# A change to a kernel

A Trainium2 kernel in raw Bass. Each change is traced through the code before it is run; then its result is given, and at the end why.

## The inputs

From the reference program:

~~~python
kernel_name = 'mk_adaln_ffn_d2_seqx_r4_42fb34'
~~~

The reference program's inputs, by name, type and shape:

~~~text
x: float32 [4, 512, 512]
fside_BxSxS_0: float32 [4, 512, 512]
cond_512: float32 [4, 128]
L0_cond_w: float32 [512]
L0_cond_u: float32 [512]
L0_ffn_W: float32 [512, 512]
L0_ffn_gate_w: float32 [8, 512]
L0_ffn_A: float32 [8, 16, 512]
L0_ffn_B: float32 [8, 512, 16]
L1_cond_w: float32 [512]
L1_cond_u: float32 [512]
L1_ffn_router_w: float32 [512, 8]
L1_ffn_Wa: float32 [8, 512, 128]
L1_ffn_Wb: float32 [8, 128, 512]
~~~

## The kernel

This version passes the check below. Parts that the changes do not touch are left out, as marked.

~~~python
from contextlib import ExitStack
from math import log
import concourse.bass as bass
from concourse import mybir
F32 = mybir.dt.float32
F32R = mybir.dt.float32r
U32 = mybir.dt.uint32
ALU = mybir.AluOpType
ACT = mybir.ActivationFunctionType
AX = mybir.AxisListType
P = 128
B, T, C = 4, 512, 512
CT = C // P
TT = T // P
NE = 8
# ... lines 16 to 23 left out
SMALL = 10
def build(nc, xT, kT, cond, wu_dram, w_ffn0, gate0, lora_a, lora_b, router1, wa1, wb1, out,
          comb_dram):
    with ExitStack() as ctx:
        def sb(name, shape, dt=F32):
            return ctx.enter_context(nc.sbuf_tensor(name, shape, dt))
        def sem(name):
            return ctx.enter_context(nc.semaphore(name))
        x_sb = sb("x_sb", [P, B * CT * T])
        k_sb = sb("k_sb", [P, CT, T])
        cond0 = sb("cond0", [P, CT, T])
        cond1 = sb("cond1", [P, CT, T])
# ... lines 36 to 49 left out
        sig = sb("sig", [P, 2, T])
        lora_h = sb("lora_h", [P, T])
        sq = sb("sq", [P, T])
        ss = sb("ss", [P, T])
        combT = ss[0:NE, :]
# ... lines 55 to 60 left out
        iota = sb("iota", [P, TT, 2, NE])
        wu = sb("wu", [P, 2, 2, CT])
        dec = sb("dec", [P, B * 2 * CT])
        omd2 = sb("omd2", [P, B * 2 * CT])
        om = sb("om", [P, B * 2 * CT])
        tf = sb("tf", [P, B])
        half = sb("half", [P, B])
# ... lines 68 to 74 stand in the diff
        oh = sb("oh", [P, TT, 2, NE])
        dlt = sb("dlt", [P, TT])
        edl = sb("edl", [P, TT])
        den2 = sb("den2", [P, TT])
        rec2 = sb("rec2", [P, TT])
        wp = sb("wp", [P, TT, 2])
        cw = sb("cw", [P, TT, NE])
        rn = sb("rn", [P, TT])
        acc = ctx.enter_context(nc.psum_tensor("acc", [P, 4, T], F32))
        hb = ctx.enter_context(nc.psum_tensor("hb", [P, 3, T], F32))
# ... lines 85 to 94 stand in the diff
        consts_done, setup_v, setup_a, decay_done = (sem(n) for n in ("consts_done", "setup_v", "setup_a", "decay_done"))
        kc_done, fwd_done, bwd_done, den_done, ratio_done = (sem(n) for n in ("kc_done", "fwd_done", "bwd_done", "den_done", "ratio_done"))
        exp_done, scaled_done, lnd_done, y_done = (sem(n) for n in ("exp_done", "scaled_done", "lnd_done", "y_done"))
# ... lines 98 to 104 stand in the diff
        ffn0_done, acc_read, ct_done, ct_evac = sem("ffn0_done"), sem("acc_read"), sem("ct_done"), sem("ct_evac")
        h_done, hs_done, hi_done, lo_done, exp_out_done = (sem(n) for n in ("h_done", "hs_done", "hi_done", "lo_done", "exp_out_done"))
        ffn1_done = sem("ffn1_done")
# ... lines 108 to 130 stand in the diff
            sp.dma_start(wu[:], wu_dram).then_inc(wu_in, 16)
            for ct in range(CT):
                sp.dma_start(k_sb[:, ct, :], kT[0, ct]).then_inc(k_in[ct], 16)
            sp.dma_start(x_sb[:, 0:CT * T], xT[0]).then_inc(x_in, 16)
            sp.dma_start(wgate[:], gate0).then_inc(wf_in, 16)
            sp.dma_start(wlora_a[:], lora_a).then_inc(wf_in, 16)
# ... lines 137 to 145 stand in the diff
                    sp.dma_start(k_sb[:, ct, :], kT[b, ct]).then_inc(k_in[ct], 16)
            def comb_store(f):
                sp.wait_ge(ct_evac, f + 1)
                sp.dma_start(comb_dram, combT).then_inc(comb_out, 16)
                sp.wait_ge(comb_out, f * 16 + 16)
            def comb_load(f, *experts):
                for e in experts:
                    if e >= 4:
                        sp.wait_ge(hs_done, f * 8 + e - 3)
                    elif f > 0:
                        sp.wait_ge(acc_read, acc_count(f - 1, 1, 0))
                    sp.dma_start(comb[:, e % 4, :], comb_dram[e, :].partition_broadcast(P)).then_inc(comb_in[e % 4], 16)
            def store(f):
# ... lines 159 to 190 stand in the diff
            sp.wait_ge(y_out, 16 * B * CT)
        @block.vector
        def _(dve):
            V = nc.vector
            dve.wait_ge(c_in, 16)
            V.tensor_reduce(tf[:], cond_bc.rearrange("p (b d) -> p b d", b=B), AX.X, ALU.add).then_inc(setup_v, 1)
            V.memset(lntiny[:, 0:1], LN_TINY).then_inc(setup_v, 1)
            V.memset(lntiny[:, 1:2], 0.5 * log(SS_SCALE)).then_inc(setup_v, 1)
            dve.wait_ge(setup_a, 3)
            V.tensor_scalar(half[:], tf[:], 1.0, None, ALU.add).then_inc(setup_v, 1)
            dve.wait_ge(setup_v, 4)
            V.reciprocal(tf[:], half[:]).then_inc(setup_v, 1)
            dve.wait_ge(setup_v, 5)
            V.tensor_scalar(half[:], tf[:], 0.5, 0.5, ALU.mult, ALU.add).then_inc(setup_v, 1)
            V.tensor_scalar(ln_gain[:], tf[:], 0.2, 0.8, ALU.mult, ALU.add).then_inc(setup_v, 1)
            dve.wait_ge(setup_v, 6)
            base = wu[:, 0].rearrange("p l c -> p (l c)")
            for b in range(B):
                V.tensor_scalar(dec[:, b * 8:b * 8 + 8], base, half[:, b:b + 1], None, ALU.mult).then_inc(setup_v, 1)
            dve.wait_ge(setup_v, 11)
            V.tensor_scalar(om[:], dec[:], -1.0, 1.0, ALU.mult, ALU.add).then_inc(setup_v, 1)
            dve.wait_ge(setup_v, 12)
            V.scalar_tensor_tensor(omd2[:], dec[:], 1.0, om[:], ALU.add, ALU.mult).then_inc(decay_done, 1)
# ... lines 214 to 220 stand in the diff
                V.tensor_scalar(eu[:, ct, :], k_sb[:, ct, :], wu[:, 1, l, ct:ct + 1], CLAMP, ALU.add, ALU.min).then_inc(kc_done, 1)
            def forward(tile):
                b, l, ct = tile
                d = col(dec, b, l, ct).broadcast_to([P, T])
                dve.wait_ge(ekv_done, s_of(b, l, ct) + 1)
                for f in (fd, fn):
                    V.tensor_tensor_scan(f[:, ct, :], d, f[:, ct, :], 0.0, ALU.mult, ALU.add).then_inc(fwd_done, 1)
            def backward(tile):
                b, l, ct = tile
                s = s_of(b, l, ct)
                d = col(dec, b, l, ct).broadcast_to([P, T - 1])
                for n, f in enumerate((fd, fn)):
                    dve.wait_ge(scaled_done, s * 2 + (n + 1))
                    back = f[:, ct, 0:T - 1][:, ::-1]
                    V.tensor_tensor_scan(back, d, back, f[:, ct, T - 1:T], ALU.mult, ALU.add).then_inc(bwd_done, 1)
                dve.wait_ge(bwd_done, s * 2 + 1)
                dve.wait_ge(exp_done, s * 2 + 2)
                V.tensor_tensor(fd[:, ct, :], fd[:, ct, :], eu[:, ct, :], ALU.add).then_inc(den_done, 1)
            def ratio(tile):
                b, l, ct = tile
                s = s_of(b, l, ct)
                dve.wait_ge(y_done, s + 1)
                dve.wait_ge(num_done, s + 1)
                if l == 1 and b > 0:
                    dve.wait_ge(c1lo_done, b * 4 + ct - 3)
                    dve.wait_ge(logits_done, group(b - 1, 1) + 1)
                dst = cond1[:, ct, :] if l else fn[:, ct, :]
                V.scalar_tensor_tensor(dst, fd[:, ct, :], 1.0 / DEN_MIN, fn[:, ct, :], ALU.min, ALU.mult).then_inc(ratio_done, 1)
            def cut_x(tile):
                b, l, ct = tile
                if l == 0:
# ... lines 252 to 266 stand in the diff
                n0 = z * SMALL
                def sync_to(n):
                    dve.wait_ge(small, n0 + n)
                dve.wait_ge(logits_done, z + 1)
                if l == 0:
                    V.tensor_copy(lg[:], lgp[0]).then_inc(small, 1)
                else:
                    dve.wait_ge(lnss_done, b + 1)
                    V.tensor_scalar(rn[:], rn[:], log(NORM_MIN ** 2 * SS_SCALE), None, ALU.max).then_inc(ssmax_done, 1)
# ... lines 276 to 282 stand in the diff
                sync_to(2)
                V.tensor_tensor(dlt[:], mx[:, :, 1], mx[:, :, 0], ALU.subtract).then_inc(small, 1)
                for t in range(TT):
                    last = V.max_index(mi[:, t, :], mx[:, t, :], lg[:, t, :])
                last.then_inc(small, 1)
                sync_to(4)
                V.tensor_copy(idxf[:], mi[:, :, 0:2]).then_inc(small, 1)
                dve.wait_ge(edl_done, z + 1)
                V.tensor_scalar(den2[:], edl[:], 1.0, None, ALU.add).then_inc(small, 1)
                sync_to(5)
                dve.wait_ge(consts_done, 3 + NE)
                V.tensor_tensor(oh[:], iota[:], idxf[:].unsqueeze(3).broadcast_to([P, TT, 2, NE]), ALU.is_equal).then_inc(small, 1)
                sync_to(6)
                V.reciprocal(rec2[:], den2[:]).then_inc(small, 1)
# ... lines 297 to 308 left out
            def weigh_lora(b):
                dve.wait_ge(lorah_done, b * 4 + 4)
                dve.wait_ge(wrep_evac, b + 1)
                V.tensor_tensor(lora_h[:], hb[:, 0, :], lora_h[:], ALU.mult).then_inc(lorah_used, 1)
            def residual0(b):
                for o in range(CT):
                    dve.wait_ge(ffn0_done, b * 4 + (o + 1))
                    V.tensor_tensor(x_tile(b, o), acc[:, o, :], x_tile(b, o), ALU.add).then_inc(acc_read, 1)
            def weigh(f, e):
                n = f * 8 + e
                dve.wait_ge(h_done, n + 1)
                dve.wait_ge(comb_in[e % 4], f * 32 + e // 4 * 16 + 16)
                if e >= 2:
                    dve.wait_ge(lo_done, n - 1)
                elif f > 0:
                    dve.wait_ge(acc_read, acc_count(f - 1, 1, 0))
                V.tensor_tensor(hs[:, e % 2, :], hb[:, (e + 2) % 3, :], comb[:, e % 4, :], ALU.mult).then_inc(hs_done, 1)
            def residual1(f):
# ... lines 327 to 387 stand in the diff
            residual0(3)
# ... lines 389 to 395 stand in the diff
            top2(3, 1)
            for e in range(NE):
                weigh(3, e)
            residual1(3)
        @block.scalar
        def _(act):
            A = nc.scalar.activation
            nc.scalar.preload_act_table_set("natural_log_exp_and_others")
            act.wait_ge(wu_in, 16)
            A(wu[:, 0], wu[:, 0], ACT.Exp).then_inc(setup_a, 1)
            act.wait_ge(setup_a, 1)
            A(wu[:, 0], wu[:, 0], ACT.Exp, scale=-1.0).then_inc(setup_a, 1)
            act.wait_ge(setup_v, 1)
            A(tf[:], tf[:], ACT.Exp, scale=-1.0).then_inc(setup_a, 1)
            def exps(tile):
                b, l, ct = tile
                for n, buf in enumerate((fd, eu)):
                    act.wait_ge(kc_done, s_of(b, l, ct) * 2 + (n + 1))
                    A(buf[:, ct, :], buf[:, ct, :], ACT.Exp).then_inc(exp_done, 1)
            def scale(tile):
                b, l, ct = tile
                for n, f in enumerate((fd, fn)):
                    act.wait_ge(fwd_done, s_of(b, l, ct) * 2 + (n + 1))
                    A(f[:, ct, 0:T - 1], f[:, ct, 0:T - 1], ACT.Copy, scale=col(omd2, b, l, ct)).then_inc(scaled_done, 1)
            def log_den(tile):
                b, l, ct = tile
                act.wait_ge(den_done, s_of(b, l, ct) + 1)
                A(fd[:, ct, :], fd[:, ct, :], ACT.Ln, bias=lntiny[:, 0:1]).then_inc(lnd_done, 1)
            def inverse_den(tile):
                b, l, ct = tile
                act.wait_ge(lnd_done, s_of(b, l, ct) + 1)
# ... lines 427 to 433 stand in the diff
                elif step == 1:
                    act.wait_ge(sig_exp, s + 1)
                    A(buf, buf, ACT.Ln, bias=1.0).then_inc(sig_ln, 1)
# ... lines 437 to 459 stand in the diff
            def split_hi(f, ct):
                if f > 0:
                    act.wait_ge(h_done, f * 8)
                act.wait_ge(cond_done[1], f * 4 + ct + 1)
                A(cond1_hi[:, ct, :], cond1[:, ct, :], ACT.Copy).then_inc(c1hi_done, 1)
            def hi_part(f, e):
                n = f * 8 + e
                act.wait_ge(hs_done, n + 1)
                if e >= 2:
                    act.wait_ge(exp_out_done, f * 7 + e - 1)
                elif f > 0:
                    act.wait_ge(acc_read, acc_count(f - 1, 1, 0))
                A(hs_hi[:, e % 2, :], hs[:, e % 2, :], ACT.Copy).then_inc(hi_done, 1)
            def gates1(b):
                act.wait_ge(logits_done, group(b, 1) + 1)
                A(rn[:], ssp, ACT.Ln, scale=SS_SCALE, bias=lntiny[:, 0:1]).then_inc(lnss_done, 1)
                act.wait_ge(ssmax_done, b + 1)
                A(rn[:], rn[:], ACT.Exp, scale=-0.5, bias=lntiny[:, 1:2]).then_inc(rn_done, 1)
                edl_step(b, 1)
            def evac_combT(f):
# ... lines 480 to 488 stand in the diff
            act.wait_ge(decay_done, 1)
# ... lines 490 to 544 stand in the diff
            evac_combT(2)
# ... lines 546 to 552 stand in the diff
                split_hi(3, ct)
            gates1(3)
            evac_combT(3)
            for e in range(NE):
                hi_part(3, e)
        @block.gpsimd
        def _(pool):
            G = nc.gpsimd
            G.memset(ident[:], 0.0).then_inc(consts_done, 1)
            pool.wait_ge(consts_done, 1)
            G.affine_select(out=ident[:], in_=ident[:], compare_op=ALU.not_equal, fill=1.0, base=0,
                            pattern=[[-1, P]], channel_multiplier=1).then_inc(consts_done, 1)
            G.memset(ones[:], 1.0).then_inc(consts_done, 1)
            for e in range(NE):
                G.memset(iota[:, :, :, e:e + 1], float(e)).then_inc(consts_done, 1)
# ... lines 568 to 576 stand in the diff
                b, l, ct = tile
                s = s_of(b, l, ct)
                pool.wait_ge(den_done, s + 1)
                G.tensor_tensor(eu[:, ct, :], eu[:, ct, :], k_sb[:, ct, :], ALU.mult).then_inc(g_done, 1)
                pool.wait_ge(g_done, s + 1)
# ... lines 582 to 601 stand in the diff
            def lo_part(f, e):
# ... lines 603 to 680 stand in the diff
                split_lo(3, ct)
            for e in range(NE):
                lo_part(3, e)
        @block.tensor
        def _(pe):
            MM = nc.tensor.matmul
# ... lines 687 to 699 stand in the diff
            def lora_in(b, k):
                MM(hb[:, 0, :], wlora_a[:, k, :], cond0[:, k, :], start=k == 0, stop=k == CT - 1).then_inc(lorah_done, 1)
            def gate0_logits(b, t, k, start):
# ... lines 703 to 706 left out
            def ffn0_tile(b, k, gates):
                for o in range(CT):
                    gates(o)
                    if k == 0 and b > 0:
                        pe.wait_ge(acc_read, acc_before(b, 0, o))
                    mm = MM(acc[:, o, :], wffn[:, k, o * P:(o + 1) * P], cond0[:, k, :], start=k == 0, stop=False)
                mm.then_inc(cond0_used, 1)
            def ffn0_arriving(b):
                for k in range(CT):
                    pe.wait_ge(cond_done[0], b * 4 + k + 1)
                    lora_in(b, k)
                    ffn0_tile(b, k, lambda t: gate0_logits(b, t, k, k == 0 and t == 0))
            def ffn0_gates_first(b):
                pe.wait_ge(cond_done[0], b * 4 + 4)
                for k in range(CT):
                    lora_in(b, k)
                def gates(t):
                    for k in range(CT):
                        gate0_logits(b, t, k, k == 0)
                ffn0_tile(b, 0, gates)
            def lora_weights(b):
                pe.wait_ge(cw_done, group(b, 0) + 1)
                for t in range(TT):
                    mm = MM(hb[:, 1, t * P:(t + 1) * P], lora_h[:, t * P:(t + 1) * P], ident[:], start=True, stop=True)
                mm.then_inc(wrep_done, 1)
            def lora_out(b):
                pe.wait_ge(lorah_used, b + 1)
                for o in range(CT):
# ... lines 735 to 741 stand in the diff
                mm.then_inc(ct_done, 1)
            def hidden(f, e):
                if e == 2:
# ... lines 745 to 751 left out
            def expert_out(f, e):
                pe.wait_ge(lo_done, f * 8 + (e + 1))
                for o in range(CT):
                    if e == 0:
                        pe.wait_ge(acc_read, acc_before(f, 1, o))
                    for n, (w, h) in enumerate(((wb_hi, hs_hi), (wb_hi, hs_lo), (wb_lo, hs_hi))):
                        mm = MM(acc[:, o, :], w[:, e, o * P:(o + 1) * P], h[:, e % 2, :], start=e == 0 and n == 0,
                                stop=e == NE - 1 and n == 2)
                    if e == NE - 1:
                        mm.then_inc(ffn1_done, 1)
                if e < NE - 1:
# ... lines 763 to 769 stand in the diff
                for e in range(NE):
                    if e + 2 < NE:
                        hidden(f, e + 2)
# ... lines 773 to 786 stand in the diff
                router1_step(b - 1)
                ffn0_tile(b, 2, no_gates)
                lora_weights(b)
                ffn0_tile(b, 3, no_gates)
                turn_comb(b - 1)
                lora_out(b)
# ... lines 793 to 798 left out
_SHAPES = {
    "xT": (B, P, CT, T), "kT": (B, CT, P, T), "cond": (1, B * P), "wu": (P, 2, 2, CT), "w_ffn0": (P, CT, C),
# ... lines 801 to 836 left out
~~~

## The check

Each version is built for the chip and then run in the instruction-level simulator with its race detector on. The run must end, and the outputs must be finite and agree with the reference within bounds. A version can fail by a data race, a semaphore race, a deadlock, NaN or inf, wrong values, a read of memory that it has not written, or a refusal by the build. The simulator fills memory that was never written with NaN and refuses most reads of bytes that still belong to an earlier tile. The race detector takes semaphore waits and drains, with what follows from them, as order. Queue order serves between TensorE's matmuls and transposes, except in the row-tile case below; on another engine it does not order a compute instruction's write after an earlier compute instruction's read, whatever the distance. It also counts as data races, when nothing orders them, two engines on one PSUM bank and 32-partition quadrant, reads included; two matmuls from different row tiles of one tiling mode into one bank and quadrant; and two Pool instructions in which different Q7 cores both read or both write the same 16 partitions, the cores being counted from each operand's start partition. A wait on an engine's compute instruction covers its earlier compute instructions. Most reads of SBUF or PSUM bytes last written under another tensor's name are refused, padding included.

## Change 1, to the kernel above

~~~diff
--- before.py
+++ after.py
@@ -68,7 +68,6 @@
         ln_gain = sb("ln_gain", [P, B])
         lntiny = sb("lntiny", [P, 2])
         lg = sb("lg", [P, TT, NE])
-        mx_ready = sb("mx_ready", [P, 1])
         mx = sb("mx", [P, TT, 8])
         mi = sb("mi", [P, TT, 8], U32)
         idxf = sb("idxf", [P, TT, 2])
@@ -85,10 +84,11 @@
         mis = ctx.enter_context(nc.psum_tensor("mis", [P, T], F32))
         lgp = [mis[:, 0:32].rearrange("p (t e) -> p t e", t=TT), mis[:, 32:64].rearrange("p (t e) -> p t e", t=TT)]
         ssp = mis[:, 64:64 + TT]
-        stage = x_sb[:, 2 * CT * T:4 * CT * T]
+        HALF = NE * C // 2
+        stage = [x_sb[:, i * HALF:(i + 1) * HALF] for i in (2, 3, 1, 2)]
         cond_bc = comb[:, 0, :]
         x_in, c_in, wu_in, wf_in, wg_in = sem("x_in"), sem("c_in"), sem("wu_in"), sem("wf_in"), sem("wg_in")
-        raw_in = sem("raw_in")
+        raw_in = [sem(f"raw_in{i}") for i in range(4)]
         k_in = [sem(f"k_in{i}") for i in range(CT)]
         comb_in = [sem(f"comb_in{i}") for i in range(4)]
         comb_out, y_out = sem("comb_out"), sem("y_out")
@@ -98,7 +98,7 @@
         ekv_done, g_done, num_done = sem("ekv_done"), sem("g_done"), sem("num_done")
         xc_done, sig_exp, sig_ln, sig_done = (sem(n) for n in ("xc_done", "sig_exp", "sig_ln", "sig_done"))
         cond_done = [sem("cond0_done"), sem("cond1_done")]
-        sq_steps, ss_done = sem("sq_steps"), sem("ss_done")
+        squared, sq_added = sem("squared"), sem("sq_added")
         logits_done, small, edl_done, cw_done = sem("logits_done"), sem("small"), sem("edl_done"), sem("cw_done")
         lnss_done, ssmax_done, rn_done = sem("lnss_done"), sem("ssmax_done"), sem("rn_done")
         lorah_done, cond0_used, wrep_done, wrep_evac, lorah_used = sem("lorah_done"), sem("cond0_used"), sem("wrep_done"), sem("wrep_evac"), sem("lorah_used")
@@ -108,23 +108,32 @@
         c1hi_done, c1lo_done = sem("c1hi_done"), sem("c1lo_done")
         whi_done, wlo_done = sem("whi_done"), sem("wlo_done")
         block = ctx.enter_context(nc.Block())
-        GROUPS = [(0, 0), (1, 0), (0, 1), (2, 0), (1, 1), (3, 0), (2, 1), (3, 1)]
+        GROUPS = [(0, 0), (0, 1), (1, 0), (2, 0), (1, 1), (3, 0), (2, 1), (3, 1)]
+        WKV = [(0, 0), (0, 1), (1, 0), (1, 1), (2, 0), (3, 0), (2, 1), (3, 1)]
+        K_KEPT = [(0, 1), (1, 1)]
+        K_LOADS = [g for g in WKV if g not in K_KEPT]
+        RUNS = [WKV[0:5], WKV[5:7], WKV[7:8]]
         def group(b, l):
             return GROUPS.index((b, l))
         def s_of(b, l, ct):
+            return WKV.index((b, l)) * CT + ct
+        def sig_of(b, l, ct):
             return group(b, l) * CT + ct
-        ACC = [(0, 0), (1, 0), (0, 1), (2, 0), (1, 1), (3, 0), (2, 1), (3, 1)]
+        def k_count(b, l):
+            return 16 * (K_LOADS.index((b, 0 if (b, l) in K_KEPT else l)) + 1)
         def acc_count(b, l, o):
-            return ACC.index((b, l)) * CT + o + 1
+            return group(b, l) * CT + o + 1
         def acc_before(b, l, o):
             return acc_count(b, l, o) - CT
         def x_tile(b, ct):
             return x_sb[:, (b * CT + ct) * T:(b * CT + ct + 1) * T]
         def col(t, b, l, ct):
             return t[:, b * 8 + l * 4 + ct:b * 8 + l * 4 + ct + 1]
-        def tiles_of(b):
-            groups = [[(0, 0), (1, 0), (0, 1)], [(2, 0), (1, 1)], [(3, 0), (2, 1)], [(3, 1)]][b]
-            return [(bb, l, ct) for bb, l in groups for ct in range(CT)]
+        TILES = [[(b, l, ct) for b, l in run for ct in range(CT)] for run in RUNS]
+        def tile_at(run, n):
+            return TILES[run][n] if 0 <= n < len(TILES[run]) else None
+        def sig_apart(tile):
+            return tile[:2] in K_KEPT
         @block.sync
         def _(sp):
             sp.dma_start(cond_bc, cond.partition_broadcast(P)).then_inc(c_in, 16)
@@ -137,9 +146,12 @@
             sp.dma_start(wffn[:], w_ffn0).then_inc(wf_in, 16)
             sp.dma_start(wlora_b[:], lora_b).then_inc(wf_in, 16)
             sp.dma_start(wrouter[:], router1).then_inc(wf_in, 16)
-            sp.wait_ge(x_in, 16)
-            sp.dma_start(x_sb[:, CT * T:2 * CT * T], xT[1]).then_inc(x_in, 16)
-            sp.dma_start(stage, wa1).then_inc(raw_in, 16)
+            sp.dma_start(stage[0], wa1[:, 0:HALF]).then_inc(raw_in[0], 16)
+            sp.dma_start(stage[1], wa1[:, HALF:]).then_inc(raw_in[1], 16)
+            sp.dma_start(stage[2], wb1[:, 0:HALF]).then_inc(raw_in[2], 16)
+            def x_load(b):
+                sp.wait_ge(x_in, 16 * b)
+                sp.dma_start(x_sb[:, b * CT * T:(b + 1) * CT * T], xT[b]).then_inc(x_in, 16)
             def k_load(b, l, *cts):
                 for ct in cts:
                     sp.wait_ge(g_done, s_of(b, l, ct) - 3)
@@ -159,32 +171,33 @@
                 for o in range(CT):
                     sp.wait_ge(acc_read, acc_count(f, 1, o))
                     sp.dma_start(out[f, :, o, :], x_tile(f, o)).then_inc(y_out, 16)
-            k_load(1, 0, 0, 1, 2, 3)
-            k_load(0, 1, 0, 1)
-            sp.wait_ge(wlo_done, 1)
-            sp.dma_start(stage, wb1).then_inc(raw_in, 16)
-            k_load(0, 1, 2, 3)
             sp.wait_ge(wlo_done, 2)
-            for n in (2, 3):
-                sp.wait_ge(x_in, 16 * n)
-                sp.dma_start(x_sb[:, n * CT * T:(n + 1) * CT * T], xT[n]).then_inc(x_in, 16)
-            for b in range(1, B):
-                if b + 1 < B:
-                    k_load(b + 1, 0, 0, 1, 2, 3)
-                else:
-                    k_load(b, 1, 0, 1, 2, 3)
-                comb_store(b - 1)
-                comb_load(b - 1, 0, 1, 2, 3)
-                if b + 1 < B:
-                    k_load(b, 1, 0, 1)
-                    comb_load(b - 1, 4)
-                    k_load(b, 1, 2)
-                    comb_load(b - 1, 5)
-                    k_load(b, 1, 3)
-                    comb_load(b - 1, 6, 7)
-                else:
-                    comb_load(b - 1, 4, 5, 6, 7)
-                store(b - 1)
+            sp.dma_start(stage[3], wb1[:, HALF:]).then_inc(raw_in[3], 16)
+            k_load(1, 0, 0)
+            sp.wait_ge(wlo_done, 6)
+            x_load(1)
+            k_load(1, 0, 1, 2, 3)
+            sp.wait_ge(wlo_done, 8)
+            x_load(2)
+            x_load(3)
+            comb_store(0)
+            comb_load(0, *range(NE))
+            k_load(2, 0, 0, 1, 2, 3)
+            store(0)
+            k_load(3, 0, 0, 1, 2, 3)
+            comb_store(1)
+            comb_load(1, 0, 1, 2, 3)
+            k_load(2, 1, 0, 1)
+            comb_load(1, 4)
+            k_load(2, 1, 2)
+            comb_load(1, 5)
+            k_load(2, 1, 3)
+            comb_load(1, 6, 7)
+            store(1)
+            k_load(3, 1, 0, 1, 2, 3)
+            comb_store(2)
+            comb_load(2, *range(NE))
+            store(2)
             comb_store(B - 1)
             comb_load(B - 1, *range(NE))
             store(B - 1)
@@ -214,7 +227,7 @@
             dve.wait_ge(decay_done, 1)
             def cut(tile):
                 b, l, ct = tile
-                dve.wait_ge(k_in[ct], group(b, l) * 16 + 16)
+                dve.wait_ge(k_in[ct], k_count(b, l))
                 if (b, l) != (0, 0):
                     dve.wait_ge(ratio_done, s_of(b, l, ct) - 3)
                 V.tensor_scalar(fd[:, ct, :], k_sb[:, ct, :], CLAMP, None, ALU.min).then_inc(kc_done, 1)
@@ -252,15 +265,14 @@
                     dve.wait_ge(x_in, b * 16 + 16)
                 else:
                     dve.wait_ge(acc_read, acc_count(b, 0, ct))
-                s = s_of(b, l, ct)
+                s = sig_of(b, l, ct)
                 if s >= 2:
                     pb, pl = GROUPS[(s - 2) // CT]
                     dve.wait_ge(cond_done[pl], pb * CT + (s - 2) % CT + 1)
                 V.tensor_scalar(sig[:, ct % 2, :], x_tile(b, ct), X_MIN, None, ALU.max).then_inc(xc_done, 1)
             def condition1(b, ct):
-                s = s_of(b, 1, ct)
-                dve.wait_ge(sig_done, s + 1)
-                dve.wait_ge(ratio_done, s + 1)
+                dve.wait_ge(sig_done, sig_of(b, 1, ct) + 1)
+                dve.wait_ge(ratio_done, s_of(b, 1, ct) + 1)
                 V.tensor_tensor(cond1[:, ct, :], cond1[:, ct, :], sig[:, ct % 2, :], ALU.mult).then_inc(cond_done[1], 1)
             def top2(b, l):
                 z = group(b, l)
@@ -276,7 +288,6 @@
                     dve.wait_ge(rn_done, b + 1)
                     V.tensor_tensor(lg[:], lgp[1], rn[:].unsqueeze(2).broadcast_to([P, TT, NE]), ALU.mult).then_inc(small, 1)
                 sync_to(1)
-                V.memset(mx_ready[:], 0.0)
                 for t in range(TT):
                     last = V.max(mx[:, t, :], lg[:, t, :])
                 last.then_inc(small, 1)
@@ -327,61 +338,69 @@
                 for o in range(CT):
                     dve.wait_ge(ffn1_done, f * 4 + (o + 1))
                     V.tensor_tensor(x_tile(f, o), acc[:, o, :], x_tile(f, o), ALU.add).then_inc(acc_read, 1)
-            def tick(n, b):
-                tiles = tiles_of(b)
-                if 0 <= n + 1 < len(tiles):
-                    cut(tiles[n + 1])
-                if 0 <= n < len(tiles):
-                    forward(tiles[n])
-                if 0 <= n - 1 < len(tiles):
-                    cut_x(tiles[n - 1])
-                    backward(tiles[n - 1])
-                if 0 <= n - 2 < len(tiles):
-                    ratio(tiles[n - 2])
-                    if tiles[n - 2][1] == 1:
-                        condition1(tiles[n - 2][0], tiles[n - 2][2])
-            for n in range(-1, 6):
-                tick(n, 0)
+            def tick(n, run):
+                to_cut, to_scan, to_return, to_divide = (tile_at(run, n + i) for i in (1, 0, -1, -2))
+                if to_cut:
+                    cut(to_cut)
+                if to_scan:
+                    forward(to_scan)
+                if to_return:
+                    if not sig_apart(to_return):
+                        cut_x(to_return)
+                    backward(to_return)
+                if to_divide:
+                    ratio(to_divide)
+                    if to_divide[1] == 1 and not sig_apart(to_divide):
+                        condition1(to_divide[0], to_divide[2])
+            def ticks(run, first, end):
+                for n in range(first, end):
+                    tick(n, run)
+            def late_condition(b):
+                for o in range(CT):
+                    dve.wait_ge(ffn0_done, b * 4 + (o + 1))
+                    V.tensor_tensor(x_tile(b, o), acc[:, o, :], x_tile(b, o), ALU.add).then_inc(acc_read, 1)
+                    if o >= 2:
+                        condition1(b, o - 2)
+                    cut_x((b, 1, o))
+                condition1(b, 2)
+                condition1(b, 3)
+            ticks(0, -1, 7)
             top2(0, 0)
-            tick(6, 0)
+            ticks(0, 7, 8)
             weigh_lora(0)
-            tick(7, 0)
-            residual0(0)
-            for n in range(8, 12):
-                tick(n, 0)
-            top2(1, 0)
-            tick(12, 0)
-            weigh_lora(1)
-            tick(13, 0)
-            residual0(1)
+            ticks(0, 8, 9)
+            late_condition(0)
+            ticks(0, 9, 10)
             top2(0, 1)
-            for n in range(-1, 2):
-                tick(n, 1)
+            ticks(0, 10, 11)
             weigh(0, 0)
             weigh(0, 1)
-            for n in range(2, 8):
-                tick(n, 1)
-                weigh(0, n)
-            tick(8, 1)
+            for n in range(11, 17):
+                tick(n, 0)
+                weigh(0, n - 9)
+            ticks(0, 17, 18)
             residual1(0)
-            tick(9, 1)
-            tick(-1, 2)
-            tick(0, 2)
+            ticks(0, 18, 19)
+            top2(1, 0)
+            ticks(0, 19, 20)
+            weigh_lora(1)
+            ticks(0, 20, 22)
+            late_condition(1)
+            ticks(1, -1, 1)
             top2(2, 0)
-            tick(1, 2)
+            ticks(1, 1, 2)
             top2(1, 1)
             weigh_lora(2)
-            tick(2, 2)
+            ticks(1, 2, 3)
             residual0(2)
             weigh(1, 0)
             weigh(1, 1)
             for n in range(2, 8):
-                tick(n + 1, 2)
+                tick(n + 1, 1)
                 weigh(1, n)
-            tick(9, 2)
+            tick(9, 1)
             residual1(1)
-            tick(-1, 3)
-            tick(0, 3)
+            ticks(2, -1, 1)
             top2(3, 0)
             top2(2, 1)
             weigh_lora(3)
@@ -389,7 +408,7 @@
             weigh(2, 0)
             weigh(2, 1)
             for n in range(1, 6):
-                tick(n, 3)
+                tick(n, 2)
                 weigh(2, n + 1)
             weigh(2, 7)
             residual1(2)
@@ -427,7 +446,7 @@
                 A(fd[:, ct, :], fd[:, ct, :], ACT.Exp, scale=-1.0).then_inc(y_done, 1)
             def sigmoid(tile, step):
                 b, l, ct = tile
-                s, buf = s_of(b, l, ct), sig[:, ct % 2, :]
+                s, buf = sig_of(b, l, ct), sig[:, ct % 2, :]
                 if step == 0:
                     act.wait_ge(xc_done, s + 1)
                     A(buf, buf, ACT.Exp, scale=-1.0).then_inc(sig_exp, 1)
@@ -437,23 +456,26 @@
                 else:
                     act.wait_ge(sig_ln, s + 1)
                     A(buf, buf, ACT.Exp, scale=-1.0, bias=ln_gain[:, b:b + 1]).then_inc(sig_done, 1)
-            def tick(n, b):
-                tiles = tiles_of(b)
-                if 0 <= n + 1 < len(tiles):
-                    exps(tiles[n + 1])
-                with_sig = 0 <= n - 1 < len(tiles)
-                if with_sig:
-                    sigmoid(tiles[n - 1], 0)
-                if 0 <= n < len(tiles):
-                    scale(tiles[n])
-                if with_sig:
-                    sigmoid(tiles[n - 1], 1)
-                if 0 <= n - 1 < len(tiles):
-                    log_den(tiles[n - 1])
-                if with_sig:
-                    sigmoid(tiles[n - 1], 2)
-                if 0 <= n - 1 < len(tiles):
-                    inverse_den(tiles[n - 1])
+            def tick(n, run):
+                to_cut, to_scan, to_return = (tile_at(run, n + i) for i in (1, 0, -1))
+                to_sig = None if to_return is None or sig_apart(to_return) else to_return
+                if to_cut:
+                    exps(to_cut)
+                if to_sig:
+                    sigmoid(to_sig, 0)
+                if to_scan:
+                    scale(to_scan)
+                if to_sig:
+                    sigmoid(to_sig, 1)
+                if to_return:
+                    log_den(to_return)
+                if to_sig:
+                    sigmoid(to_sig, 2)
+                if to_return:
+                    inverse_den(to_return)
+            def ticks(run, first, end):
+                for n in range(first, end):
+                    tick(n, run)
             def edl_step(b, l):
                 act.wait_ge(small, group(b, l) * SMALL + 3)
                 A(edl[:], dlt[:], ACT.Exp).then_inc(edl_done, 1)
@@ -480,9 +502,20 @@
                 act.wait_ge(ct_done, f + 1)
                 A(combT, hb[0:NE, 1, :], ACT.Copy).then_inc(ct_evac, 1)
             def weights_hi(which, c):
-                act.wait_ge(raw_in, 16 * (which + 1))
+                act.wait_ge(raw_in[which * 2 + c // 2], 16)
                 hi = (wa_hi[:].rearrange("p e k r -> p (e k r)"), wb_hi[:].rearrange("p e o -> p (e o)"))[which]
-                A(hi[:, c * 1024:(c + 1) * 1024], stage[:, c * 1024:(c + 1) * 1024], ACT.Copy).then_inc(whi_done, 1)
+                raw = stage[which * 2 + c // 2][:, c % 2 * 1024:(c % 2 + 1) * 1024]
+                A(hi[:, c * 1024:(c + 1) * 1024], raw, ACT.Copy).then_inc(whi_done, 1)
+            def square(b, ct):
+                act.wait_ge(cond_done[1], b * 4 + ct + 1)
+                if ct == 0:
+                    if b > 0:
+                        act.wait_ge(comb_out, b * 16)
+                    A(ss[:], cond1[:, ct, :], ACT.Square).then_inc(squared, 1)
+                    return
+                if ct > 1:
+                    act.wait_ge(sq_added, b * 3 + (ct - 1))
+                A(sq[:], cond1[:, ct, :], ACT.Square).then_inc(squared, 1)
             act.wait_ge(setup_v, 7)
             A(ln_gain[:], ln_gain[:], ACT.Ln).then_inc(setup_a, 1)
             act.wait_ge(setup_a, 4)
@@ -490,55 +523,63 @@
             def wrep_to_sbuf(b):
                 act.wait_ge(wrep_done, b + 1)
                 A(lora_h[:], hb[:, 1, :], ACT.Copy).then_inc(wrep_evac, 1)
-            for n in range(-1, 6):
+            def late_sigmoids(b):
+                for ct in (0, 2):
+                    for step in range(3):
+                        sigmoid((b, 1, ct), step)
+                        sigmoid((b, 1, ct + 1), step)
+            for n in range(-1, 9):
                 tick(n, 0)
-                if n >= 2:
-                    weights_hi(0, n - 2)
-            edl_step(0, 0)
-            tick(6, 0)
-            wrep_to_sbuf(0)
-            tick(7, 0)
-            for n in range(8, 12):
-                tick(n, 0)
-                weights_hi(1, n - 8)
-            edl_step(1, 0)
-            tick(12, 0)
-            wrep_to_sbuf(1)
-            tick(13, 0)
+                if n == 6:
+                    edl_step(0, 0)
+                if n == 7:
+                    wrep_to_sbuf(0)
+                if n >= 1:
+                    weights_hi((n - 1) // 4, (n - 1) % 4)
+            late_sigmoids(0)
             for ct in range(CT):
+                square(0, ct)
                 split_hi(0, ct)
+            ticks(0, 9, 10)
             gates1(0)
-            tick(-1, 1)
+            ticks(0, 10, 11)
             evac_combT(0)
-            tick(0, 1)
-            tick(1, 1)
             hi_part(0, 0)
             hi_part(0, 1)
-            for n in range(2, 8):
-                tick(n, 1)
-                hi_part(0, n)
-            tick(8, 1)
-            tick(9, 1)
-            tick(-1, 2)
+            for n in range(11, 17):
+                tick(n, 0)
+                hi_part(0, n - 9)
+            ticks(0, 17, 19)
+            edl_step(1, 0)
+            ticks(0, 19, 20)
+            wrep_to_sbuf(1)
+            ticks(0, 20, 22)
+            late_sigmoids(1)
+            for ct in range(CT):
+                square(1, ct)
+            tick(-1, 1)
             for ct in range(CT):
                 split_hi(1, ct)
-            tick(0, 2)
+            tick(0, 1)
             edl_step(2, 0)
-            tick(1, 2)
+            tick(1, 1)
             gates1(1)
             wrep_to_sbuf(2)
-            tick(2, 2)
+            tick(2, 1)
             evac_combT(1)
             hi_part(1, 0)
             hi_part(1, 1)
             for n in range(2, 8):
-                tick(n + 1, 2)
+                tick(n + 1, 1)
                 hi_part(1, n)
-            tick(9, 2)
-            tick(-1, 3)
+                if n >= 5:
+                    square(2, n - 5)
+            tick(9, 1)
+            square(2, 3)
+            tick(-1, 2)
             for ct in range(CT):
                 split_hi(2, ct)
-            tick(0, 3)
+            tick(0, 2)
             edl_step(3, 0)
             gates1(2)
             wrep_to_sbuf(3)
@@ -546,7 +587,9 @@
             hi_part(2, 0)
             hi_part(2, 1)
             for n in range(1, 6):
-                tick(n, 3)
+                tick(n, 2)
+                if n >= 2:
+                    square(3, n - 2)
                 hi_part(2, n + 1)
             hi_part(2, 7)
             for ct in range(CT):
@@ -568,9 +611,8 @@
             def ekv_step(tile):
                 b, l, ct = tile
                 s = s_of(b, l, ct)
-                if s >= CT:
-                    pb, pl = GROUPS[s // CT - 1]
-                    pool.wait_ge(cond_done[pl], pb * CT + ct + 1)
+                if s >= CT and WKV[s // CT - 1][1] == 0:
+                    pool.wait_ge(cond_done[0], WKV[s // CT - 1][0] * CT + ct + 1)
                 pool.wait_ge(exp_done, s * 2 + 1)
                 G.tensor_tensor(fn[:, ct, :], fd[:, ct, :], k_sb[:, ct, :], ALU.mult).then_inc(ekv_done, 1)
             def numerator(tile):
@@ -582,20 +624,22 @@
                 pool.wait_ge(bwd_done, s * 2 + 2)
                 G.tensor_tensor(fn[:, ct, :], fn[:, ct, :], eu[:, ct, :], ALU.add).then_inc(num_done, 1)
             def condition0(b, ct):
-                s = s_of(b, 0, ct)
-                pool.wait_ge(sig_done, s + 1)
-                pool.wait_ge(ratio_done, s + 1)
+                pool.wait_ge(sig_done, sig_of(b, 0, ct) + 1)
+                pool.wait_ge(ratio_done, s_of(b, 0, ct) + 1)
                 if b > 0:
                     pool.wait_ge(cond0_used, b * 4 + ct - 3)
                 G.tensor_tensor(cond0[:, ct, :], fn[:, ct, :], sig[:, ct % 2, :], ALU.mult).then_inc(cond_done[0], 1)
-            def tick(n, b):
-                tiles = tiles_of(b)
-                if 0 <= n + 1 < len(tiles):
-                    ekv_step(tiles[n + 1])
-                if 0 <= n - 1 < len(tiles):
-                    numerator(tiles[n - 1])
-                if 0 <= n - 2 < len(tiles) and tiles[n - 2][1] == 0:
-                    condition0(tiles[n - 2][0], tiles[n - 2][2])
+            def tick(n, run):
+                to_cut, to_return, to_divide = (tile_at(run, n + i) for i in (1, -1, -2))
+                if to_cut:
+                    ekv_step(to_cut)
+                if to_return:
+                    numerator(to_return)
+                if to_divide and to_divide[1] == 0:
+                    condition0(to_divide[0], to_divide[2])
+            def ticks(run, first, end):
+                for n in range(first, end):
+                    tick(n, run)
             def split_lo(f, ct):
                 pool.wait_ge(c1hi_done, f * 4 + (ct + 1))
                 G.tensor_tensor(cond1_lo[:, ct, :], cond1[:, ct, :], cond1_hi[:, ct, :].bitcast(F32), ALU.subtract).then_inc(c1lo_done, 1)
@@ -603,78 +647,60 @@
                 n = f * 8 + e
                 pool.wait_ge(hi_done, n + 1)
                 G.tensor_tensor(hs_lo[:, e % 2, :], hs[:, e % 2, :], hs_hi[:, e % 2, :].bitcast(F32), ALU.subtract).then_inc(lo_done, 1)
-            def squares(b, ct):
-                pool.wait_ge(cond_done[1], b * 4 + ct + 1)
-                n0 = b * 6
-                if ct == 0:
-                    if b > 0:
-                        pool.wait_ge(comb_out, b * 16)
-                    G.tensor_tensor(ss[:], cond1[:, 0, :], cond1[:, 0, :], ALU.mult).then_inc(sq_steps, 1)
-                    return
+            def add_square(b, ct):
+                pool.wait_ge(squared, b * 4 + ct + 1)
                 if ct > 1:
-                    pool.wait_ge(sq_steps, n0 + (2 * ct - 1))
-                G.tensor_tensor(sq[:], cond1[:, ct, :], cond1[:, ct, :], ALU.mult).then_inc(sq_steps, 1)
-                pool.wait_ge(sq_steps, n0 + 2 * ct)
-                G.tensor_tensor(ss[:], ss[:], sq[:], ALU.add).then_inc(ss_done if ct == CT - 1 else sq_steps, 1)
+                    pool.wait_ge(sq_added, b * 3 + (ct - 1))
+                G.tensor_tensor(ss[:], ss[:], sq[:], ALU.add).then_inc(sq_added, 1)
             def weights_lo(which, c):
                 pool.wait_ge(whi_done, which * 4 + c + 1)
                 hi, lo = ((wa_hi, wa_lo), (wb_hi, wb_lo))[which]
                 how = ("p e k r -> p (e k r)", "p e o -> p (e o)")[which]
                 part = slice(c * 1024, (c + 1) * 1024)
-                last = G.tensor_tensor(lo[:].rearrange(how)[:, part], stage[:, part],
-                                       hi[:].rearrange(how)[:, part].bitcast(F32), ALU.subtract)
-                if c == 3:
-                    last.then_inc(wlo_done, 1)
-            for n in range(-1, 12):
+                raw = stage[which * 2 + c // 2][:, c % 2 * 1024:(c % 2 + 1) * 1024]
+                G.tensor_tensor(lo[:].rearrange(how)[:, part], raw,
+                                hi[:].rearrange(how)[:, part].bitcast(F32), ALU.subtract).then_inc(wlo_done, 1)
+            for n in range(-1, 9):
                 tick(n, 0)
-                if 2 <= n < 6:
-                    weights_lo(0, n - 2)
-                if n >= 8:
-                    weights_lo(1, n - 8)
-                if n >= 10:
-                    squares(0, n - 10)
-            for n in (12, 13):
-                tick(n, 0)
-                squares(0, n - 10)
+                if n >= 1:
+                    weights_lo((n - 1) // 4, (n - 1) % 4)
             for ct in range(CT):
+                if ct > 0:
+                    add_square(0, ct)
                 split_lo(0, ct)
-            for n in range(-1, 2):
-                tick(n, 1)
+            ticks(0, 9, 11)
             lo_part(0, 0)
             lo_part(0, 1)
-            for n in range(2, 8):
+            for n in range(11, 17):
+                tick(n, 0)
+                lo_part(0, n - 9)
+            ticks(0, 17, 22)
+            for ct in range(1, CT):
+                add_square(1, ct)
+            for n in (-1, 0):
                 tick(n, 1)
-                if n >= 6:
-                    squares(1, n - 6)
-                lo_part(0, n)
-            for n in (8, 9):
-                tick(n, 1)
-                squares(1, n - 6)
-            for n in (-1, 0):
-                tick(n, 2)
                 split_lo(1, 2 * n + 2)
                 split_lo(1, 2 * n + 3)
-            tick(1, 2)
-            tick(2, 2)
+            ticks(1, 1, 3)
             lo_part(1, 0)
             lo_part(1, 1)
             for n in range(2, 8):
-                tick(n + 1, 2)
-                if n >= 5:
-                    squares(2, n - 5)
+                tick(n + 1, 1)
                 lo_part(1, n)
-            tick(9, 2)
-            squares(2, 3)
+                if n >= 6:
+                    add_square(2, n - 5)
+            tick(9, 1)
+            add_square(2, 3)
             for n in (-1, 0):
-                tick(n, 3)
+                tick(n, 2)
                 split_lo(2, 2 * n + 2)
                 split_lo(2, 2 * n + 3)
             lo_part(2, 0)
             lo_part(2, 1)
             for n in range(1, 6):
-                tick(n, 3)
-                if n >= 2:
-                    squares(3, n - 2)
+                tick(n, 2)
+                if n >= 3:
+                    add_square(3, n - 2)
                 lo_part(2, n + 1)
             lo_part(2, 7)
             for ct in range(CT):
@@ -687,13 +713,13 @@
             pe.wait_ge(wf_in, 16 * 5)
             pe.wait_ge(consts_done, 3 + NE)
             def router1_step(b):
-                if b + 1 < B:
+                if b in (1, 2):
                     pe.wait_ge(small, group(b + 1, 0) * SMALL + 1)
                 pe.wait_ge(cond_done[1], b * 4 + 4)
                 for t in range(TT):
                     for k in range(CT):
                         MM(lgp[1][:, t, :], cond1[:, k, t * P:(t + 1) * P], wrouter[:, k, :], start=k == 0, stop=k == CT - 1)
-                pe.wait_ge(ss_done, b + 1)
+                pe.wait_ge(sq_added, b * 3 + 3)
                 for t in range(TT):
                     mm = MM(ssp[:, t:t + 1], ss[:, t * P:(t + 1) * P], ones[:, 0:1], start=True, stop=True)
                 mm.then_inc(logits_done, 1)
@@ -735,7 +761,7 @@
                     MM(acc[:, o, :], wlora_b[:, o * P:(o + 1) * P], lora_h[:], start=False, stop=True).then_inc(ffn0_done, 1)
             def turn_comb(f):
                 pe.wait_ge(cw_done, group(f, 1) + 1)
-                if f + 1 < B:
+                if f in (1, 2):
                     pe.wait_ge(wrep_evac, f + 2)
                 for t in range(TT):
                     mm = MM(hb[0:NE, 1, t * P:(t + 1) * P], cw[:, t, :], ident[:], start=True, stop=True)
@@ -763,7 +789,7 @@
                     mm.then_inc(exp_out_done, 1)
             def ffn1_first(f):
                 pe.wait_ge(c1lo_done, f * 4 + 4)
-                pe.wait_ge(wlo_done, 2)
+                pe.wait_ge(wlo_done, 8)
                 hidden(f, 0)
             def ffn1_rest(f):
                 hidden(f, 1)
@@ -773,14 +799,19 @@
                     expert_out(f, e)
             def no_gates(t):
                 pass
-            for b in (0, 1):
-                ffn0_arriving(b)
-                lora_weights(b)
-                lora_out(b)
+            ffn0_arriving(0)
+            lora_weights(0)
+            lora_out(0)
             router1_step(0)
             ffn1_first(0)
             turn_comb(0)
             ffn1_rest(0)
+            ffn0_gates_first(1)
+            for k in (1, 2):
+                ffn0_tile(1, k, no_gates)
+            lora_weights(1)
+            ffn0_tile(1, 3, no_gates)
+            lora_out(1)
             for b in (2, 3):
                 ffn0_gates_first(b)
                 ffn0_tile(b, 1, no_gates)
~~~

### Trace

1. Hunks in diff order.
 - `mx_ready` buffer goes.
 - `stage` becomes four x_sb slices of `HALF = 2048` columns, and `raw_in` becomes four semaphores.
 - `sq_steps`/`ss_done` become `squared`/`sq_added`.
 - GROUPS is reordered. WKV, K_KEPT, K_LOADS, RUNS, `sig_of`, `k_count`, TILES, `tile_at` and `sig_apart` are new.
 - SP: half-sized weight loads, `x_load`, new k_load order, new comb order.
 - DVE: `cut` waits on `k_count`, `cut_x`/`condition1` use `sig_of`, the memset leaves `top2`, `tick` is rewritten, `late_condition` is new, and the schedule is new.
 - ACT: `tick`, `weights_hi`, `square`, `late_sigmoids`, schedule.
 - Pool: `ekv_step` wait, `condition0`, `tick`, `add_square`, `weights_lo` (one increment per part), schedule.
 - PE: waits in `router1_step`, `turn_comb`, `ffn1_first`; batch 1 now follows the first experts.

2. Does dropping `V.memset(mx_ready[:], 0.0)` lose an order? `V.max` writes mx after `sync_to(1)`, which waits small >= 10z+1. That increment follows group z-1's reads of mx on the same queue, each semaphore-counted, and a wait on an engine's compute instruction covers its earlier compute instructions. No other printed line names `mx_ready`. Nothing is lost.

3. Stage slices: stage[0] is columns 4096..6143, stage[1] 6144..8191, stage[2] 2048..4095, stage[3] 4096..6143 again. x of batch 0 is 0..2047, so it is disjoint. stage[3]'s load waits `wlo_done` 2, meaning parts c=0,1 of wa are subtracted by Pool; each subtraction waited on `whi_done`, so ACT's reads are covered too. `x_load(1)` waits `wlo_done` 6, which is wa's four parts and wb's c=0,1, exactly the users of 2048..4095. `x_load(2)` and `x_load(3)` wait for 8. The four raw_in semaphores have one DMA each, so no partial count can mislead.

4. k reuse: K_LOADS = (0,0),(1,0),(2,0),(3,0),(2,1),(3,1). `k_count(0,1)` = 16, `k_count(1,0)` = `k_count(1,1)` = 32, (2,0) 48, (3,1) 96. SP loads in that order. `k_load(1,0,ct)` has s = 8+ct and waits g_done >= 5+ct, the last Pool read of k for tile (0,1,ct). DVE's cuts of that tile come before its den_done, which g waits for. Both values and overwrites agree.

5. fn reuse in `ekv_step`: s=4 has WKV[0]=(0,0), so it waits cond_done[0] >= 1, condition0's read of fn. Pool issues condition0 of tile 0 in tick 2 and ekv of tile 4 in tick 3. For s=8 the previous group is (0,1) with no direct wait; `exp_done` 17 follows `kc_done` 17, and that cut waited `ratio_done` >= 5, the ratio of (0,1,0), which read fn. That is ordered.

6. Does `sig_of` follow the order in which sig is used? RUNS[0] = WKV[0:5] = (0,0),(0,1),(1,0),(1,1),(2,0), 20 tiles. cut_x runs for (0,0) in ticks 1..4, (0,1) in `late_condition(0)`, (1,0) in ticks 9..12, (2,0) in ticks 17..20, then (1,1) in `late_condition(1)`. This is GROUPS order, so xc_done counts match.

7. DVE schedule by hand, with `to_divide = tile_at(run, n-2)`. `ticks(0, -1, 7)` covers n = -1..6: ratios of tiles 0..4. `ticks(0, 7, 8)` is n=7: ratio of tile 5. `ticks(0, 8, 9)` is n=8: cut 9, forward 8, backward 7, ratio of tile 6 = (0,1,2). `ratio_done` has been raised 7 times. Then comes `late_condition(0)`.

8. Inside `late_condition(0)`: is everything it waits for issued by then?
 - o=0: ffn0_done 1; cut_x s=4 waits cond_done[0] >= 3.
 - o=1: cut_x s=5 waits cond_done[0] >= 4, from Pool's tick 5.
 - o=2: condition1(0,0) waits sig_done >= 5 and ratio_done >= 5, both reachable; cut_x s=6 waits cond_done[1] >= 1, just raised.
 - o=3: condition1(0,1) waits ratio_done >= 6; cut_x s=7 waits cond_done[1] >= 2.
 - condition1(0,2) waits `ratio_done` >= s_of(0,1,2)+1 = 7. Met.
 - condition1(0,3) waits `ratio_done` >= s_of(0,1,3)+1 = 4+3+1 = 8.

9. Who raises ratio_done to 8? Only `ratio` on DVE increments it, once per call. Tile 7 = (0,1,3) is divided in tick n=9, and `ticks(0, 9, 10)` stands after `late_condition(0)` on the same DVE queue. DVE waits on an increment from its own later instruction. No other engine touches ratio_done.

10. Could the reading of the tick be off by one? `(tile_at(run, n + i) for i in (1, 0, -1, -2))` unpacks to `to_cut, to_scan, to_return, to_divide`, so the fourth is n-2. For batch 1 the call follows `ticks(0, 20, 22)`: tick 21 divides tile 19, and (1,1,3) is tile 15, so that call is sound. Only batch 0's call comes a tick early.

11. Is that point reached?
 - `top2(0,0)` after tick 6 needs logits, which need cond_done[0] >= 4 (Pool tick 5), and `edl_step(0,0)`, placed after ACT's tick 6.
 - `weigh_lora(0)` needs `wrep_to_sbuf(0)`, placed after ACT's tick 7.
 - Cut of tile 8 in tick 7 needs `k_load(1,0,0)`: wlo_done 2 and g_done 5, available by Pool's tick 5.
 - Cut of tile 9 in tick 8 needs SP past `wlo_done` 6, which is Pool's n=6 part (1,1).
 - ACT's `late_sigmoids(0)` follows its tick 8, and nothing printed before it waits on DVE's tick 9.
 The printed lines carry DVE to the stuck wait.

12. Remaining places, briefly. `square(0, ct)` on ACT waits cond_done[1] up to 4, which condition1(0,3) never gives, so ACT, then Pool's `add_square`, stall too, and PE's `router1_step(0)` stalls on the same cond_done[1] count. Squares alternate through `squared` and `sq_added` (3 per batch), and `router1_step` waits 3b+3, consistent.

13. Weighing: the stage reuse, k reuse and sig order close on the waits quoted. The self-wait at condition1(0,3) holds on every schedule: ratio_done stops at 7 while 8 is required. No race found comes earlier. The forecast is a deadlock on DVE, with the other engines piling up behind it.

Verdict before the run: it deadlocks (chance of passing: 3 in 100).

### Result

The version deadlocked.

~~~text
DeadlockException: Deadlock detected!
simulate(): machine quiescent with 41 timeline(s) still parked — deadlock:
  Core 0: DVE waits for an instruction of its own.
  Core 0: DVE is stuck at I-458 (TensorTensor, kernel.py:276): ratio_done (Sem127) is 7 and must be >= 8. DVE I-478 (
~~~

## Trying a fix

Step 9 found this. The printed message puts DVE at `ratio_done` 7, needing 8, for an instruction of its own; it is cut after I-478. `condition1(0, 3)` must follow tick 9's `ratio`, while that tick's `cut_x` still needs `condition1(0, 2)` before it, so only the last call moves.

~~~diff
--- before.py
+++ after.py
@@ -364,5 +364,4 @@
                     cut_x((b, 1, o))
                 condition1(b, 2)
-                condition1(b, 3)
             ticks(0, -1, 7)
             top2(0, 0)
@@ -372,4 +371,5 @@
             late_condition(0)
             ticks(0, 9, 10)
+            condition1(0, 3)
             top2(0, 1)
             ticks(0, 10, 11)
@@ -387,4 +387,5 @@
             ticks(0, 20, 22)
             late_condition(1)
+            condition1(1, 3)
             ticks(1, -1, 1)
             top2(2, 0)
~~~

Tick 9's `cut_x` of (1, 0, 0) needs `cond_done[1]` 3, already raised, and `ratio` of tile 7 needs only tick 8 of ACT and Pool. The moved call then finds `ratio_done` 8 and reads `sig` half 1, which tick 10 overwrites only after `cond_done[1]` 4. It also precedes `top2(0, 1)`, whose logits need it. Batch 1 keeps its order. A hidden second fault in the later schedule is the main risk. Chance of passing: 85 in 100.

The patched version passed the check.

The pass confirms the forecast: no second fault shows in the later schedule, though the patched version was not run on a chip. The patch cures the fault by reordering one call, with no wait added or loosened. `condition1(0, 3)` now stands behind the whole of tick 9 on DVE, so `square(0, 3)` and ACT's own tick 9 behind it start after that. Batch 1's call only changes its line, not its place.

## Why change 1 failed

An in-order queue cannot pass a wait that only its own later instruction meets; the rule comes from the code and the failing run. Before the change `tick` called `ratio` and then `condition1` on the same tile, so the increment always stood ahead of its wait. `late_condition` parted the two. The Trainium skill's PSUM page calls the VectorE queue strict FIFO, so a chip would hang too (not run).

The trace in hindsight. Steps 8 and 9 decided it, and step 11 rightly brings DVE to that point.

Step 2 is false in "each semaphore-counted": only the last of the four `V.max_index` calls in a group increments `small`; the others are covered by the wait on that later one. Step 3 is false in "exactly the users of 2048..4095": of the six parts that `wlo_done` 6 counts, only wb's c=0,1 read `stage[2]`; wa's four read columns 4096..8191. Step 9's "No other engine touches ratio_done" is too wide: Pool's `condition0` waits on it; what holds is that no other engine raises it. None of these touches the verdict.

The patched version's pass, with stage, k and sig handling unchanged, agrees with steps 3 to 6 in the simulator. Its run also clears the stalls that step 12 names as consequences.

To carry over. When a consumer of a software-pipelined tile is pulled out of the tick loop into a batch on the same engine, count the producer's increments issued up to that call, including the tick's lag, and compare with the highest count the batch waits for.
